# Rescheduling of side work across slots (output transposes, query/key projections, attention diagonals) and splitting of the layer-norm chains by node tile in a two-layer graph megakernel

A Trainium2 kernel in raw Bass, reviewed for correctness before it was run.

## The reference

~~~python
import numpy as np
import jax
import jax.numpy as jnp
def _softmax(x, axis=-1):
    return jax.nn.softmax(x, axis=axis)
def _gelu(x):
    return jax.nn.gelu(x, approximate=True)
def _silu(x):
    return jax.nn.silu(x)
def _sigmoid(x):
    return jax.nn.sigmoid(x)
def _layernorm(x, axis=-1, eps=1e-05):
    m = jnp.mean(x, axis=axis, keepdims=True)
    v = jnp.var(x, axis=axis, keepdims=True)
    return (x - m) / jnp.sqrt(v + eps)
def _scatter_add(tgt, idx, src, axis=0):
    return tgt.at[idx].add(src)
def _segment_sum(src, seg, n):
    return jax.ops.segment_sum(src, seg, n)
kernel_name = 'mk_adj_preln_d2_adj_r2_eddee1'
def setup_inputs(seed: int=0):
    np.random.seed(seed)
    _w = jnp.asarray
    def _rec_inputs():
        import jax
        import jax.numpy as jnp
        _gk = jax.random.key(seed)
        x = -0.0001538 + 1 * jax.random.normal(jax.random.fold_in(_gk, 1), (16, 512, 384), jnp.float32)
        _a = jax.random.bernoulli(jax.random.fold_in(_gk, 2), 0.0078125, (16, 512, 512))
        _af = _a.astype(jnp.float32)
        _af = _af * jax.random.uniform(jax.random.fold_in(_gk, 3), (16, 512, 512), jnp.float32, 0.05, 0.999992)
        adj = _af
        return (x, adj)
    x, adj = _rec_inputs()
    def _L0_gnn_setup():
        import jax, jax.numpy as jnp
        import numpy as np
        B, N, D, H = (8, 512, 384, 12)
        HD = D // H
        def _split_heads(x):
            b, n, _ = x.shape
            return x.reshape(b, n, H, HD).transpose(0, 2, 1, 3)
        key = jax.random.key(seed)
        ks = jax.random.split(key, 10)
        input_graph = jax.random.normal(ks[0], (B, N, D), dtype=jnp.float32)
        u = jax.random.uniform(ks[1], (B, N, N), dtype=jnp.float32)
        keep = jax.random.uniform(ks[2], (B, N, N)) < 0.15
        adj = jnp.where(keep, u, 0.0)
        s = 1.0 / np.sqrt(D)
        Wq = jax.random.normal(ks[3], (D, D), dtype=jnp.float32) * s
        bq = jnp.zeros((D,), dtype=jnp.float32)
        Wk = jax.random.normal(ks[4], (D, D), dtype=jnp.float32) * s
        bk = jnp.zeros((D,), dtype=jnp.float32)
        Wv = jax.random.normal(ks[5], (D, D), dtype=jnp.float32) * s
        bv = jnp.zeros((D,), dtype=jnp.float32)
        beta = jnp.asarray(0.1, dtype=jnp.float32)
        return {'input_graph': input_graph, 'adj': adj, 'Wq': Wq, 'bq': bq, 'Wk': Wk, 'bk': bk, 'Wv': Wv, 'bv': bv, 'beta': beta}
    _L0_gnn_all = _L0_gnn_setup()
    _L0_gnn_in = {k: v for k, v in _L0_gnn_all.items() if k in ('Wq', 'bq', 'Wk', 'bk', 'Wv', 'bv', 'beta')}
    del _L0_gnn_all
    def _L1_gnn_setup():
        import jax, jax.numpy as jnp
        import numpy as np
        LN_EPS = 1e-12
        def _digcn_forward(hidden_state, adjacency_matrix, Wl, bl, Ws, bs, Wr, br, ln_w, ln_b):
            B, S, D = hidden_state.shape
            temper = jnp.asarray(D, jnp.float32) ** 0.5
            i = jnp.arange(S)
            upper = (i[None, :] > i[:, None]).astype(hidden_state.dtype)
            lower = (i[None, :] < i[:, None]).astype(hidden_state.dtype)
            def layer(h, params):
                wl, b_l, ws, b_s, wr, b_r, g, beta = params
                u = jnp.einsum('bid,bjd->bij', h, h) / temper
                a = jax.nn.softmax(u, axis=-1)
                delta = a * adjacency_matrix
                attn = delta / (jnp.sum(delta, axis=-1, keepdims=True) + 1e-10)
                hl = h @ wl.T + b_l
                hs = h @ ws.T + b_s
                hr = h @ wr.T + b_r
                diag_a = jnp.diagonal(attn, axis1=1, axis2=2)
                ctx = jnp.einsum('bij,bjd->bid', attn * upper, hl) + diag_a[..., None] * hs + jnp.einsum('bij,bjd->bid', attn * lower, hr)
                mean = ctx.mean(-1, keepdims=True)
                var = ctx.var(-1, keepdims=True)
                o = (ctx - mean) / jnp.sqrt(var + LN_EPS) * g + beta
                return (jax.nn.relu(o), None)
            out, _ = jax.lax.scan(layer, hidden_state, (Wl, bl, Ws, bs, Wr, br, ln_w, ln_b))
            return out
        key = jax.random.key(seed)
        ks = jax.random.split(key, 6)
        B, S, D, L = (8, 512, 384, 2)
        scale = (1.0 / D) ** 0.5
        hidden_state = jax.random.normal(ks[0], (B, S, D), jnp.float32)
        adjacency_matrix = (jax.random.uniform(ks[1], (B, S, S)) < 0.05).astype(jnp.float32)
        Wl = jax.random.normal(ks[2], (L, D, D), jnp.float32) * scale
        Ws = jax.random.normal(ks[3], (L, D, D), jnp.float32) * scale
        Wr = jax.random.normal(ks[4], (L, D, D), jnp.float32) * scale
        bl = jnp.zeros((L, D), jnp.float32)
        bs = jnp.zeros((L, D), jnp.float32)
        br = jnp.zeros((L, D), jnp.float32)
        ln_w = jnp.ones((L, D), jnp.float32)
        ln_b = jnp.zeros((L, D), jnp.float32)
        return dict(hidden_state=hidden_state, adjacency_matrix=adjacency_matrix, Wl=Wl, bl=bl, Ws=Ws, bs=bs, Wr=Wr, br=br, ln_w=ln_w, ln_b=ln_b)
    _L1_gnn_all = _L1_gnn_setup()
    _L1_gnn_in = {k: v for k, v in _L1_gnn_all.items() if k in ('Wl', 'bl', 'Ws', 'bs', 'Wr', 'br', 'ln_w', 'ln_b')}
    del _L1_gnn_all
    return {'x': x, 'adj': adj, 'L0_gnn_Wq': _L0_gnn_in['Wq'], 'L0_gnn_bq': _L0_gnn_in['bq'], 'L0_gnn_Wk': _L0_gnn_in['Wk'], 'L0_gnn_bk': _L0_gnn_in['bk'], 'L0_gnn_Wv': _L0_gnn_in['Wv'], 'L0_gnn_bv': _L0_gnn_in['bv'], 'L0_gnn_beta': _L0_gnn_in['beta'], 'L1_gnn_Wl': _L1_gnn_in['Wl'], 'L1_gnn_bl': _L1_gnn_in['bl'], 'L1_gnn_Ws': _L1_gnn_in['Ws'], 'L1_gnn_bs': _L1_gnn_in['bs'], 'L1_gnn_Wr': _L1_gnn_in['Wr'], 'L1_gnn_br': _L1_gnn_in['br'], 'L1_gnn_ln_w': _L1_gnn_in['ln_w'], 'L1_gnn_ln_b': _L1_gnn_in['ln_b']}
def reference(x, adj, L0_gnn_Wq, L0_gnn_bq, L0_gnn_Wk, L0_gnn_bk, L0_gnn_Wv, L0_gnn_bv, L0_gnn_beta, L1_gnn_Wl, L1_gnn_bl, L1_gnn_Ws, L1_gnn_bs, L1_gnn_Wr, L1_gnn_br, L1_gnn_ln_w, L1_gnn_ln_b):
    import jax
    import jax.numpy as jnp
    def _L0_gnn_ref(input_graph, adj, Wq, bq, Wk, bk, Wv, bv, beta):
        import jax, jax.numpy as jnp
        import numpy as np
        B, N, D, H = (8, 512, 384, 12)
        HD = D // H
        def _split_heads(x):
            b, n, _ = x.shape
            return x.reshape(b, n, H, HD).transpose(0, 2, 1, 3)
        q = _split_heads(input_graph @ Wq + bq)
        k = _split_heads(input_graph @ Wk + bk)
        v = _split_heads(input_graph @ Wv + bv)
        scores = jnp.einsum('bhqd,bhkd->bhqk', q, k) / jnp.sqrt(jnp.asarray(HD, input_graph.dtype))
        adj_e = adj[:, None, :, :]
        scores = scores + beta * adj_e
        scores = jnp.where(adj_e > 0, scores, jnp.asarray(-9000000000000000.0, scores.dtype))
        probs = jax.nn.softmax(scores, axis=-1)
        out = jnp.einsum('bhqk,bhkd->bhqd', probs, v)
        return out.transpose(0, 2, 1, 3).reshape(input_graph.shape[0], input_graph.shape[1], D)
    def _L1_gnn_ref(hidden_state, adjacency_matrix, Wl, bl, Ws, bs, Wr, br, ln_w, ln_b):
        import jax, jax.numpy as jnp
        import numpy as np
        LN_EPS = 1e-12
        def _digcn_forward(hidden_state, adjacency_matrix, Wl, bl, Ws, bs, Wr, br, ln_w, ln_b):
            B, S, D = hidden_state.shape
            temper = jnp.asarray(D, jnp.float32) ** 0.5
            i = jnp.arange(S)
            upper = (i[None, :] > i[:, None]).astype(hidden_state.dtype)
            lower = (i[None, :] < i[:, None]).astype(hidden_state.dtype)
            def layer(h, params):
                wl, b_l, ws, b_s, wr, b_r, g, beta = params
                u = jnp.einsum('bid,bjd->bij', h, h) / temper
                a = jax.nn.softmax(u, axis=-1)
                delta = a * adjacency_matrix
                attn = delta / (jnp.sum(delta, axis=-1, keepdims=True) + 1e-10)
                hl = h @ wl.T + b_l
                hs = h @ ws.T + b_s
                hr = h @ wr.T + b_r
                diag_a = jnp.diagonal(attn, axis1=1, axis2=2)
                ctx = jnp.einsum('bij,bjd->bid', attn * upper, hl) + diag_a[..., None] * hs + jnp.einsum('bij,bjd->bid', attn * lower, hr)
                mean = ctx.mean(-1, keepdims=True)
                var = ctx.var(-1, keepdims=True)
                o = (ctx - mean) / jnp.sqrt(var + LN_EPS) * g + beta
                return (jax.nn.relu(o), None)
            out, _ = jax.lax.scan(layer, hidden_state, (Wl, bl, Ws, bs, Wr, br, ln_w, ln_b))
            return out
        return _digcn_forward(hidden_state, adjacency_matrix, Wl, bl, Ws, bs, Wr, br, ln_w, ln_b)
    h = jnp.maximum(_layernorm(x, axis=-1), 0.0)
    x = x + _L0_gnn_ref(h, adj, L0_gnn_Wq, L0_gnn_bq, L0_gnn_Wk, L0_gnn_bk, L0_gnn_Wv, L0_gnn_bv, L0_gnn_beta)
    h = jnp.maximum(_layernorm(x, axis=-1), 0.0)
    x = x + _L1_gnn_ref(h, adj, L1_gnn_Wl, L1_gnn_bl, L1_gnn_Ws, L1_gnn_bs, L1_gnn_Wr, L1_gnn_br, L1_gnn_ln_w, L1_gnn_ln_b)
    return x
_drawn_inputs = setup_inputs
def setup_inputs(seed=0):
    import zlib
    import numpy as np
    out = dict(_drawn_inputs(seed))
    spreads = {'L0_gnn_bq': (0.0, 0.681),
     'L0_gnn_bk': (0.0, 0.8),
     'L0_gnn_bv': (0.0, 0.1),
     'L1_gnn_bl': (0.0, 0.1),
     'L1_gnn_bs': (0.0, 0.796),
     'L1_gnn_br': (0.0, 0.1),
     'L1_gnn_ln_w': (1.0, 0.2),
     'L1_gnn_ln_b': (0.0, 0.1)}
    factors = {}
    for name, (base, spread) in spreads.items():
        noise = np.random.default_rng([zlib.crc32(name.encode()), seed]).standard_normal(out[name].shape)
        drawn = base * np.exp(spread * noise) if base else spread * noise
        out[name] = jnp.asarray(drawn.astype(out[name].dtype))
    for name, factor in factors.items():
        out[name] = (out[name] * factor).astype(out[name].dtype)
    return out
~~~

## The kernel before

This version passed the check below.

Parts that the change does not touch are left out, as marked.

~~~python
from contextlib import ExitStack
from math import sqrt
import concourse.bass as bass
from concourse import mybir
F32 = mybir.dt.float32
F16 = mybir.dt.float16
ALU = mybir.AluOpType
ACT = mybir.ActivationFunctionType
P = 128
B, N, D = 16, 512, 384
H = 12
HD = D // H
T = N // P
C = D // P
G = P // HD
UNITS = H * T
STEPS = UNITS // G
LAYERS = 2
PT_RING = 6
SP_RING = 3
W_SCALE = 16.0
SCORE_SCALE = 1.0 / (sqrt(HD) * W_SCALE * W_SCALE)
MASKED = -9000000000000000.0 / SCORE_SCALE
TEMPER = 1.0 / sqrt(D)
LN_EPS, CTX_EPS = 1e-5, 1e-12
BIG = 3.0e38
PACK = 16 * 3 * G
WQ, WK, WV = 0, 1, 2
BV, GAIN1, BETA1 = 0, 7, 8
SPLITS = ((0, 0), (0, 1), (1, 0))
def w_mix(layer, mat):
    return 3 + 3 * layer + mat
def b_mix(layer, mat):
    return 1 + 3 * layer + mat
U_SLOTS = (8.5, 9.5, 10.4, 10.6)
U_EXP_SLOTS = (11, 11, 12, 12)
PER = {"v": T, "qk": 2 * C, "h1": C, "xt": C, "gt": C, "u": LAYERS * T, "pr": LAYERS * 3 * T, "wt": LAYERS * T,
       "cx": LAYERS * T, "ot": C}
def side_work(attending, mixing, ahead, lagging=True):
    out = []
    if attending:
        out += [(0, "v", 0, 0), (1, "v", 0, 1), (3, "v", 0, 2), (5, "v", 0, 3), (6, "qk", 0, 4)]
        out += [(20, "ot", 0, 0), (36, "ot", 0, 1)]
    if lagging:
        out += [(3.5, "ot", -1, 2)]
    if mixing:
        for layer in range(LAYERS):
            s = 20 * layer
            out += [(7, "xt", -1, d) if layer == 0 else (25, "gt", -1, d) for d in range(C)]
            out += [(s + U_SLOTS[t], "u", -1, T * layer + t) for t in range(T)]
            out += [(s + 11 + p * 3 // 4, "pr", -1, 3 * T * layer + p) for p in range(3 * T)]
            out += [(s + 15 + t, "wt", -1, T * layer + t) for t in range(T)]
            out += [(s + 20 + t, "cx", -1, T * layer + t) for t in range(T)]
    if attending:
        out += [(8, "qk", 0, 5)]
    if ahead:
        out += [(18 + 3 * d / 4, "h1", 1, d) for d in range(C)]
        out += [(24, "qk", 1, 0), (24.5, "qk", 1, 1), (44, "qk", 1, 2), (46, "qk", 1, 3)]
    return sorted(out, key=lambda w: w[0])
def banks(work):
    table, last = {}, {}
    for r, (slot, kind, db, k) in enumerate(work):
        bank = (len(work) - 1 - r) % 3
        table[kind, db, k] = (bank, last.get(bank))
        last[bank] = (kind, db, k)
    return table, last
def build(nc, x, adj, weights, rows, cols, beta, out):
    ctx = ExitStack()
    with ctx:
        def sb(name, shape, dt=F32):
            return ctx.enter_context(nc.sbuf_tensor(name, shape, dt))
        def sem(name):
            return ctx.enter_context(nc.semaphore(name))
        w16 = sb("w16", [P, 9, C, 2, D], F16)
        q_pack = sb("q_pack", [3 * HD, H, N], F16)
        k_pack = sb("k_pack", [3 * HD, H, N], F16)
# ... lines 77 to 81 left out
        x2 = sb("x2", [P, T, D])
        xn = sb("xn", [P, T, D])
        maskb = sb("maskb", [P, T, N])
        mask_t = sb("mask_t", [P, N])
# ... lines 86 to 107 left out
        ln_st = sb("ln_st", [P, 4, T, 2, 6])
        ln_mv = sb("ln_mv", [P, 4, T, 2])
        ln_ve = sb("ln_ve", [P, 4, T])
        ln_rs = sb("ln_rs", [P, 4, T])
        minus_half = sb("minus_half", [P, T])
        ps_s = ctx.enter_context(nc.psum_tensor("ps_s", [P, 2, N], F32))
        ps_pt = ctx.enter_context(nc.psum_tensor("ps_pt", [P, 2, N], F32))
        ps_o = ctx.enter_context(nc.psum_tensor("ps_o", [P, N], F32))
        ps_side = ctx.enter_context(nc.psum_tensor("ps_side", [P, 3, N], F32))
# ... lines 117 to 151 left out
        u_weighted = sem("u_weighted")
        u_den = sem("u_den")
        u_inv = sem("u_inv")
        u_norm = sem("u_norm")
        u_diag = sem("u_diag")
        pr_hi = sem("pr_hi")
        pr_lo = sem("pr_lo")
        wt_hi = sem("wt_hi")
        wd_ready = sem("wd_ready")
        ln_stat = [sem(f"ln_stat{k}") for k in range(4)]
        ln_aggr = [sem(f"ln_aggr{k}") for k in range(4)]
        ln_eps = [sem(f"ln_eps{k}") for k in range(4)]
        ln_inv = [sem(f"ln_inv{k}") for k in range(4)]
        ln_out = [sem(f"ln_out{k}") for k in range(4)]
        fin_gain = sem("fin_gain")
        fin_pre = sem("fin_pre")
        fin = sem("fin")
        LN1, LN2, CTX0, CTX1 = range(4)
        NCONST = 4
        def later(i):
            return not isinstance(i, int) or i > 0
        def count(eng, value):
            return value if isinstance(value, int) else eng.to_reg(value)
        def packing(w, m, b):
            if w == 1 and m < 2:
                return (packed[w][m], PACK * b) if later(b) else (first_keys[m], PACK)
            return packed[w][m], PACK * (b + 1)
        def nodes(t):
            return slice(P * t, P * t + P)
        def by_tile(dram, i):
            if isinstance(i, int):
                return dram[i].rearrange("(t p) d -> p t d", p=P)
            return dram[bass.ds(i, 1)].rearrange("o (t p) d -> p (o t) d", p=P)
        PRE, FIRST, SECOND, BODY, LAST, TAIL = "pre", "first", "second", "body", "last", "tail"
        WORK = {PRE: [(0, "h1", 1, d) for d in range(C)] + [(0, "qk", 1, k) for k in range(4)],
                FIRST: side_work(True, False, True, False), SECOND: side_work(True, True, True),
                BODY: side_work(True, True, True), LAST: side_work(True, True, False),
                TAIL: side_work(False, True, False)}
        BEFORE = {FIRST: PRE, SECOND: FIRST, BODY: SECOND, LAST: BODY, TAIL: LAST}
        TABLE = {k: banks(w)[0] for k, w in WORK.items()}
        ENDS = {k: banks(w)[1] for k, w in WORK.items()}
        MIXING, AHEAD = (SECOND, BODY, LAST, TAIL), (FIRST, SECOND, BODY)
        def unit(i, n):
            if n >= 0:
                return (i, n) if isinstance(i, int) and i < B or not isinstance(i, int) else None
            return (i - 1, n + UNITS) if later(i) else None
        def bank_of(phase, kind, db, k):
            return TABLE[phase][kind, db, k][0]
        def pieces(phase, slot, kinds):
            return [w for w in WORK[phase] if int(w[0]) == slot and w[1] in kinds]
        STATS_SLOTS = (39, 40, 41, 43)
        MIX_WEIGHT_SLOTS = (3, 7, 11, 15, 19, 23)
        def stage_of(j):
            return j if j < 2 else 2 + j % 2
        def turn_of(j):
            return 1 if j < 2 else j // 2
        def staged(j):
            if j < 2:
                flat = pt[:, :, :].rearrange("p r n -> p (r n)")[:, j * C * D:(j + 1) * C * D]
            else:
                flat = (u_sb, adj_mix)[j % 2][:, :, :].rearrange("p t n -> p (t n)")[:, 0:C * D]
            return flat.rearrange("p (c d) -> p c d", c=C)
        block = ctx.enter_context(nc.Block())
        @block.tensor
        def _(pe):
# ... lines 217 to 225 left out
            def split_product(dst, left, right, chunks):
                last = None
                terms = [(c, a, b) for c in chunks for a, b in SPLITS]
                for n, (c, a, b) in enumerate(terms):
                    last = nc.tensor.matmul(dst, left(c, a), right(c, b), start=(n == 0),
                                            stop=(n == len(terms) - 1))
                return last
            def turn(dst, src, tiles):
                for j in tiles:
                    last = nc.tensor.transpose(dst[:, nodes(j)], src(j), ident[:, :])
                return last
            def piece(phase, i, kind, db, k):
# ... lines 238 to 250 left out
                elif kind in ("h1", "xt", "gt"):
                    ln = {"h1": LN1, "xt": LN2, "gt": CTX0}[kind]
                    pe.wait_ge(ln_out[ln], T * b + T)
                    last = turn(dst, lambda j: xn[:, j, nodes(k)], range(T))
                elif kind == "u":
# ... lines 256 to 353 left out
        def _(act):
# ... lines 355 to 364 left out
            def take_output(i, m):
                act.wait_ge(pv_done, STEPS * i + T * (m + 1))
                if m > 0 or later(i):
                    act.wait_ge(filled["ot"], C * i + m)
                nc.scalar.activation(o_t[:, :], ps_o[:, :], ACT.Copy).then_inc(o_t_ready, 1)
            def side(phase, i, slot):
                for _, kind, db, k in pieces(phase, slot, ("h1", "qk", "xt", "gt", "pr", "wt")):
# ... lines 372 to 377 left out
                    if kind == "h1":
                        nc.scalar.activation(h1t[:, 0, k, :], src, ACT.Relu).then_inc(h1_hi, 1)
                    elif kind == "xt":
                        nc.scalar.activation(ht[:, 0, k, :], src, ACT.Relu).then_inc(xt_hi, 1)
                    elif kind == "qk":
                        w, m = k % 2, k // 2
# ... lines 384 to 400 left out
                    else:
                        t = k % T
                        nc.scalar.activation(wt[:, 0, :, nodes(t)], src.rearrange("p (c q) -> p c q", c=T),
                                             ACT.Copy).then_inc(wt_hi, 1)
            def exp_mix(b, layer, t):
# ... lines 406 to 442 left out
        def _(dve):
            def mask_scores(i, n):
# ... lines 445 to 447 left out
                if n >= SP_RING or later(i):
                    dve.wait_ge(p_turned, UNITS * i + n - SP_RING + 1)
                due = count(dve, UNITS * i + n + 1)
                dve.wait_ge(consts, NCONST)
                dve.wait_ge(scored, due)
                nc.vector.tensor_tensor_reduce(sp[:, n % SP_RING, :], ps_s[:, n % 2, :], maskb[:, t, :],
                                               -SCORE_SCALE, BIG, ALU.add, ALU.min,
                                               neg_max[:, n:n + 1]).then_inc(masked, 1)
            def make_mask(b, t):
                dve.wait_ge(mask_loaded[t], 16 * (b + 1))
                if t > 0 or later(b):
                    dve.wait_ge(mask_ready, T * b + t)
                nc.vector.tensor_scalar(mask_t[:, :], maskb[:, t, :], 0.0, MASKED, ALU.is_le,
                                        ALU.mult).then_inc(mask_half, 1)
                dve.wait_ge(mask_half, T * b + t + 1)
                nc.vector.scalar_tensor_tensor(out=maskb[:, t, :], in0=maskb[:, t, :], scalar=beta_t[:, 1:2],
                                               in1=mask_t[:, :], op0=ALU.mult, op1=ALU.add).then_inc(mask_ready, 1)
            def normalise_output(i, m):
                n0 = 16 * m
                dve.wait_ge(exped, UNITS * i + n0 + 16)
                nc.vector.reciprocal(rz_att[:, n0:n0 + 16], z_att[:, n0:n0 + 16]).then_inc(rz_ready, 1)
            def stats(ln, src, t, part=0):
                nc.vector.bn_stats(ln_st[:, ln, t, part, :], src).then_inc(ln_stat[ln], 1)
            def aggregate(ln, b):
                parts = 2 if ln == LN2 else 1
                due = count(dve, parts * (T * b + T))
                dve.wait_ge(consts, NCONST)
                dve.wait_ge(ln_stat[ln], due)
                for t in range(T):
                    nc.vector.bn_aggr(ln_mv[:, ln, t, :],
                                      ln_st[:, ln, t, 0:parts, :].rearrange("p a s -> p (a s)")).then_inc(ln_aggr[ln], 1)
            def normalise(ln, b, src):
                dve.wait_ge(ln_inv[ln], b + 1)
                for t in range(T):
                    nc.vector.tensor_scalar(xn[:, t, :], src[:, t, :], ln_mv[:, ln, t, 0:1], ln_rs[:, ln, t:t + 1],
                                            ALU.subtract, ALU.mult).then_inc(ln_out[ln], 1)
            def side(phase, i, slot):
                for _, kind, db, k in pieces(phase, slot, PER):
                    b = i + db
                    src = ps_side[:, bank_of(phase, kind, db, k), :]
                    layer = k // (PER[kind] // LAYERS) if kind in ("u", "pr", "wt", "cx") else 0
                    if kind == "v":
                        if isinstance(b, int) and b == 0 and k == 0:
                            dve.wait_ge(rows_loaded, 16)
                        if later(b) and k == 0:
                            dve.wait_ge(pv_done, STEPS * b)
                        dve.wait_ge(filled["v"], PER["v"] * b + k + 1)
                        nc.vector.scalar_tensor_tensor(out=v_nat[:, k, :], in0=src[:, 0:D], scalar=1.0 / W_SCALE,
                                                       in1=row_t[:, BV, :], op0=ALU.mult,
                                                       op1=ALU.add).then_inc(emptied["v"], 1)
                    elif kind == "qk":
                        w, m = k % 2, k // 2
                        dve.wait_ge(qk_hi, PER["qk"] * b + k + 1)
                        nc.vector.scalar_tensor_tensor(out=qk_split[:, w, 1, :], in0=src, scalar=col16[:, w, m:m + 1],
                                                       in1=qk_split[:, w, 0, :], op0=ALU.add,
                                                       op1=ALU.subtract).then_inc(emptied["qk"], 1)
                    elif kind in ("h1", "xt"):
                        dst, hi = (h1t, h1_hi) if kind == "h1" else (ht, xt_hi)
                        dve.wait_ge(hi, C * b + k + 1)
                        nc.vector.scalar_tensor_tensor(out=dst[:, 1, k, :], in0=src, scalar=0.0, in1=dst[:, 0, k, :],
                                                       op0=ALU.max, op1=ALU.subtract).then_inc(emptied[kind], 1)
                    elif kind == "gt":
# ... lines 510 to 515 left out
                    elif kind == "u":
                        t = k % T
                        dve.wait_ge(filled["u"], PER["u"] * b + k + 1)
                        nc.vector.tensor_scalar(u_sb[:, t, :], src, 1.0, -BIG, ALU.mult, ALU.max,
                                                accum_out=u_stat[:, 0, t:t + 1]).then_inc(emptied["u"], 1)
                        dve.wait_ge(emptied["u"], PER["u"] * b + k + 1)
                        nc.vector.tensor_scalar(u_stat[:, 6, t:t + 1], u_stat[:, 0, t:t + 1], -TEMPER, None,
                                                ALU.mult).then_inc(u_shift, 1)
                    elif kind == "pr":
                        mat, t = (k % (3 * T)) // T, k % T
# ... lines 526 to 529 left out
                        dve.wait_ge(filled["pr"], PER["pr"] * b + k + 1)
                        dst = hf[:, k % 2, :] if mat < 2 else hs[:, t, :]
                        nc.vector.scalar_tensor_tensor(out=dst, in0=src[:, 0:D], scalar=1.0 / W_SCALE,
                                                       in1=row_t[:, b_mix(layer, mat), :], op0=ALU.mult,
                                                       op1=ALU.add).then_inc(emptied["pr"], 1)
                    elif kind == "wt":
                        t = k % T
                        dve.wait_ge(wt_hi, PER["wt"] * b + k + 1)
                        nc.vector.tensor_tensor(wt[:, 1, :, nodes(t)], src.rearrange("p (c q) -> p c q", c=T),
                                                wt[:, 0, :, nodes(t)], ALU.subtract).then_inc(emptied["wt"], 1)
                    elif kind == "cx":
# ... lines 541 to 544 left out
                        dve.wait_ge(filled["cx"], PER["cx"] * b + k + 1)
                        nc.vector.scalar_tensor_tensor(out=xn[:, t, :], in0=hs[:, t, :], scalar=u_stat[:, 5, t:t + 1],
                                                       in1=src[:, 0:D], op0=ALU.mult,
                                                       op1=ALU.add).then_inc(emptied["cx"], 1)
                        dve.wait_ge(emptied["cx"], PER["cx"] * b + k + 1)
                        stats(CTX0 + layer, xn[:, t, :], t)
                    else:
                        dve.wait_ge(rz_ready, C * b + k + 1)
                        if k > 0 or later(b):
                            dve.wait_ge(x_res_ready, C * b + k)
                        dve.wait_ge(filled["ot"], PER["ot"] * b + k + 1)
                        nc.vector.tensor_tensor(o_n[:, :, :].rearrange("p t (g e) -> p (t g) e", g=G),
                                                src.rearrange("p (a e) -> p a e", e=HD),
                                                rz_att[:, 16 * k:16 * k + 16].unsqueeze(2).to_broadcast([P, 16, HD]),
                                                ALU.mult).then_inc(emptied["ot"], 1)
            def between(phase, i, slot):
                mixing, ahead, b = phase in MIXING, phase in AHEAD, i - 1
                if mixing:
                    if slot == 5:
                        dve.wait_ge(x_res_ready, C * b + C)
                        for t in range(T):
                            stats(LN2, x_res[:, t, D - P:D], t, 1)
                    if slot == 5.5:
                        aggregate(LN2, b)
                    if slot == 6:
                        if later(b):
                            dve.wait_ge(fin, T * b)
                        normalise(LN2, b, x_res)
                    for layer in range(LAYERS):
                        s = slot - 20 * layer
                        k0 = PER["u"] * b + T * layer
                        for t in [t for t in range(T) if s == U_EXP_SLOTS[t] + 0.5]:
                            if layer == 0 and t == 0:
                                dve.wait_ge(adj_loaded, 16 * (b + 1))
                            dve.wait_ge(u_exp, k0 + t + 1)
                            nc.vector.tensor_tensor_reduce(u_sb[:, t, :], u_sb[:, t, :], adj_mix[:, t, :], 1.0, 0.0,
                                                           ALU.mult, ALU.add,
                                                           u_stat[:, 2, t:t + 1]).then_inc(u_weighted, 1)
                        if s == 13:
                            dve.wait_ge(u_weighted, k0 + T)
                            nc.vector.scalar_tensor_tensor(out=u_stat[:, 3, :], in0=u_stat[:, 1, :], scalar=1e-10,
                                                           in1=u_stat[:, 2, :], op0=ALU.mult,
                                                           op1=ALU.add).then_inc(u_den, 1)
                            dve.wait_ge(u_den, LAYERS * b + layer + 1)
                            nc.vector.reciprocal(u_stat[:, 4, :], u_stat[:, 3, :]).then_inc(u_inv, 1)
                        if s == 16:
                            for t in range(T):
                                dve.wait_ge(u_norm, k0 + t + 1)
                                nc.vector.tensor_tensor_reduce(mask_t[:, nodes(t)], u_sb[:, t, nodes(t)], ident[:, :], 1.0, 0.0,
                                                               ALU.mult, ALU.add,
                                                               u_stat[:, 5, t:t + 1]).then_inc(u_diag, 1)
                    if slot == 23.5:
                        aggregate(CTX0, b)
                    if slot == 24:
                        normalise(CTX0, b, xn)
                    if slot == 43.5:
                        aggregate(CTX1, b)
                    if slot == 44:
                        normalise(CTX1, b, xn)
                    if slot in (45, 46, 47, 47.5):
                        t = (45, 46, 47, 47.5).index(slot)
                        if t == 0:
                            dve.wait_ge(x2_saved, 16 * (b + 1))
                        dve.wait_ge(fin_pre, T * b + t + 1)
                        nc.vector.scalar_tensor_tensor(out=x2[:, t, :], in0=xn[:, t, :], scalar=0.0,
                                                       in1=x2[:, t, :], op0=ALU.max,
                                                       op1=ALU.add).then_inc(fin, 1)
                if phase != TAIL and slot in STATS_SLOTS:
                    if slot == STATS_SLOTS[0]:
                        dve.wait_ge(x_res_ready, C * i + C - 1)
                    t = STATS_SLOTS.index(slot)
                    stats(LN2, x_res[:, t, 0:D - P], t)
                if phase != TAIL and slot == 8:
                    make_mask(i, T - 1)
                if slot % 16 == 2 and unit(i, slot - 6):
                    before, first = unit(i, slot - 6)
                    normalise_output(before, first // 16)
                if ahead:
                    if slot in range(11, 11 + T):
                        if slot == 11:
                            dve.wait_ge(x1_loaded, 16 * (i + 2))
                        stats(LN1, xn[:, slot - 11, :], slot - 11)
                    if slot == 14.5:
                        aggregate(LN1, i + 1)
                    if slot == 16.5:
                        normalise(LN1, i + 1, xn)
                    if slot in (38, 42, 46):
                        make_mask(i + 1, (slot - 38) // 4)
            def weight_lo(j):
                dve.wait_ge(w_hi, j + 1)
                nc.vector.scalar_tensor_tensor(out=w16[:, j, :, 1, :], in0=staged(j), scalar=W_SCALE,
                                               in1=w16[:, j, :, 0, :], op0=ALU.mult,
                                               op1=ALU.subtract).then_inc(w_lo, 1)
            def iteration(phase, i):
                for n in range(UNITS):
                    if unit(i, n) and n + 1 < UNITS:
                        mask_scores(i, n + 1)
                    elif phase in AHEAD:
                        mask_scores(i + 1, 0)
                    if phase == FIRST and n in MIX_WEIGHT_SLOTS:
                        weight_lo(3 + MIX_WEIGHT_SLOTS.index(n))
                    between(phase, i, n)
                    side(phase, i, n)
                    between(phase, i, n + 0.5)
            dve.wait_ge(const_dma, 32)
            nc.vector.tensor_scalar(col16[:, :, :], col_t[:, 0:2, :], W_SCALE, None, ALU.mult).then_inc(consts, 1)
            nc.vector.tensor_scalar(beta_t[:, 1:2], beta_t[:, 0:1], 1.0 / SCORE_SCALE, None,
                                    ALU.mult).then_inc(consts, 1)
            dve.wait_ge(x1_loaded, 16)
            for t in range(T):
                stats(LN1, xn[:, t, :], t)
            aggregate(LN1, 0)
            normalise(LN1, 0, xn)
            for j in range(3):
                weight_lo(j)
            side(PRE, -1, 0)
            for t in range(T - 1):
                make_mask(0, t)
            mask_scores(0, 0)
            iteration(FIRST, 0)
            iteration(SECOND, 1)
            with dve.Fori(2, B - 1) as i:
                iteration(BODY, i)
            iteration(LAST, B - 1)
            iteration(TAIL, B)
        @block.gpsimd
        def _(pool):
            def inverse_root(ln, b):
                due = count(pool, T * b + T)
                pool.wait_ge(consts, NCONST)
                pool.wait_ge(ln_aggr[ln], due)
                nc.gpsimd.tensor_scalar(ln_ve[:, ln, :], ln_mv[:, ln, :, 1], LN_EPS if ln in (LN1, LN2) else CTX_EPS,
                                        1.0, ALU.add, ALU.mult).then_inc(ln_eps[ln], 1)
                pool.wait_ge(ln_eps[ln], b + 1)
                nc.gpsimd.tensor_tensor(ln_rs[:, ln, :], ln_ve[:, ln, :], minus_half[:, :],
                                        ALU.pow).then_inc(ln_inv[ln], 1)
            def side(phase, i, slot):
                for _, kind, db, k in pieces(phase, slot, ("gt", "pr", "wt", "ot")):
                    b = i + db
                    if kind == "gt":
                        if k % 2 == 0:
                            continue
                        pool.wait_ge(gt_hi, C * b + k + 1)
                        nc.gpsimd.tensor_tensor(ht[:, 1, k, :], hr[:, k % 2, :], ht[:, 0, k, :],
                                                ALU.subtract).then_inc(gt_lo, 1)
                    elif kind == "pr":
                        layer, mat, t = k // (3 * T), (k % (3 * T)) // T, k % T
                        if mat == 2:
                            continue
                        pool.wait_ge(pr_hi, 2 * T * LAYERS * b + 2 * T * layer + T * mat + t + 1)
                        nc.gpsimd.tensor_tensor(h16[:, mat, 1, t, :], hf[:, k % 2, :], h16[:, mat, 0, t, :],
                                                ALU.subtract).then_inc(pr_lo, 1)
                    elif kind == "wt":
                        t = k % T
                        pool.wait_ge(emptied["wt"], PER["wt"] * b + k + 1)
                        for above in range(2):
                            nc.gpsimd.tensor_tensor(wd[:, above, :, t, :], wt[:, :, t, nodes(t)], tri[:, above, :, :],
                                                    ALU.mult).then_inc(wd_ready, 1)
                    else:
                        if k == 0:
                            pool.wait_ge(xr_loaded, 16 * (b + 1))
                        pool.wait_ge(emptied["ot"], C * b + k + 1)
                        nc.gpsimd.tensor_tensor(x_res[:, :, nodes(k)], x_res[:, :, nodes(k)], o_n[:, :, :],
                                                ALU.add).then_inc(x_res_ready, 1)
            def between(phase, i, slot):
                mixing, ahead, b = phase in MIXING, phase in AHEAD, i - 1
                if mixing:
                    for at, ln in ((5, LN2), (23, CTX0), (43, CTX1)):
                        if slot == at:
                            inverse_root(ln, b)
                    for layer in range(LAYERS):
                        if slot == 13 + 20 * layer:
                            due = count(pool, LAYERS * b + layer + 1)
                            pool.wait_ge(consts, NCONST)
                            pool.wait_ge(u_inv, due)
                            for t in range(T):
                                nc.gpsimd.tensor_scalar(u_sb[:, t, :], u_sb[:, t, :], u_stat[:, 4, t:t + 1], 1.0,
                                                        ALU.mult, ALU.mult).then_inc(u_norm, 1)
                    if slot == 44:
                        for t in range(T):
                            pool.wait_ge(ln_out[CTX1], T * b + t + 1)
                            nc.gpsimd.tensor_tensor(xn[:, t, :], xn[:, t, :], row_t[:, GAIN1, :],
                                                    ALU.mult).then_inc(fin_gain, 1)
                            pool.wait_ge(fin_gain, T * b + t + 1)
                            nc.gpsimd.tensor_tensor(xn[:, t, :], xn[:, t, :], row_t[:, BETA1, :],
                                                    ALU.add).then_inc(fin_pre, 1)
                if ahead:
                    if slot == 15:
                        inverse_root(LN1, i + 1)
            def iteration(phase, i):
                for n in range(UNITS):
                    side(phase, i, n)
                    between(phase, i, n)
            nc.gpsimd.memset(ident[:, :], 0.0).then_inc(w_made, 1)
            nc.gpsimd.memset(tri[:, :, :, :], 1.0).then_inc(w_made, 1)
            nc.gpsimd.memset(minus_half[:, :], -0.5).then_inc(w_made, 1)
            pool.wait_ge(w_made, 3)
            nc.gpsimd.affine_select(out=ident[:, :], in_=ident[:, :], compare_op=ALU.not_equal, fill=1.0, base=0,
                                    pattern=[[-1, P]], channel_multiplier=1).then_inc(w_made, 1)
            nc.gpsimd.affine_select(out=tri[:, 0, :, :], in_=tri[:, 0, :, :], compare_op=ALU.is_gt, fill=0.0, base=0,
                                    pattern=[[0, 2], [-1, P]], channel_multiplier=1).then_inc(consts, 1)
            nc.gpsimd.affine_select(out=tri[:, 1, :, :], in_=tri[:, 1, :, :], compare_op=ALU.is_gt, fill=0.0, base=0,
                                    pattern=[[0, 2], [1, P]], channel_multiplier=-1).then_inc(consts, 1)
            pool.wait_ge(w_made, 4)
            inverse_root(LN1, 0)
            for m in range(2):
                pool.wait_ge(emptied["qk"], 2 * m + 2)
                for r, half in enumerate((0, 1, 0)):
                    for g in range(G):
                        nc.gpsimd.dma_start(k_pack[HD * r:HD * r + HD, G * m + g, :],
                                            qk_split[HD * g:HD * g + HD, 1, half, :]).then_inc(first_keys[m], 16)
            iteration(FIRST, 0)
            iteration(SECOND, 1)
            with pool.Fori(2, B - 1) as i:
                iteration(BODY, i)
            iteration(LAST, B - 1)
            iteration(TAIL, B)
        @block.sync
        def _(sp_q):
            def pack(b, k):
                w, m = k % 2, k // 2
                due = count(sp_q, PER["qk"] * b + k + 1)
                sp_q.wait_ge(consts, NCONST)
                sp_q.wait_ge(emptied["qk"], due)
                if later(b):
                    due = count(sp_q, UNITS * (b - 1) + 16 * (m + 1))
                    sp_q.wait_ge(consts, NCONST)
                    sp_q.wait_ge(scored, due)
                dst = q_pack if w == 0 else k_pack
                order = (0, 0, 1) if w == 0 else (0, 1, 0)
                for r, half in enumerate(order):
                    for g in range(G):
                        sp_q.dma_start(dst[HD * r:HD * r + HD, G * m + g, :],
                                       qk_split[HD * g:HD * g + HD, w, half, :]).then_inc(packed[w][m], 16)
            def load_mask(b, t):
                src = by_tile(adj, b)[:, t, :]
                if later(b):
                    due = count(sp_q, UNITS * (b - 1) + 16 * (C - 1) + G * (t + 1))
                    sp_q.wait_ge(consts, NCONST)
                    sp_q.wait_ge(masked, due)
                sp_q.dma_start(maskb[:, t, :], src).then_inc(mask_loaded[t], 16)
            def iteration(phase, i):
                mixing, ahead, b = phase in MIXING, phase in AHEAD, i - 1
                for slot in range(UNITS):
# ... lines 789 to 800 left out
                    if phase != TAIL and slot == 6:
                        src = by_tile(x, i)
                        if mixing:
# ... lines 804 to 807 left out
                            sp_q.wait_ge(consts, NCONST)
                            sp_q.wait_ge(ln_out[LN2], due)
                        sp_q.dma_start(x_res[:, :, :], src).then_inc(xr_loaded, 16)
                    if ahead and slot == 7:
                        src = by_tile(x, i + 1)
# ... lines 813 to 816 left out
                        else:
                            due = count(sp_q, C * (i + 1))
                            sp_q.wait_ge(consts, NCONST)
                            sp_q.wait_ge(filled["h1"], due)
                        sp_q.dma_start(xn[:, :, :], src).then_inc(x1_loaded, 16)
                    if phase != TAIL and slot == 34:
                        src = by_tile(adj, i)
# ... lines 824 to 827 left out
                        else:
                            sp_q.wait_ge(w_lo, 8)
                        sp_q.dma_start(adj_mix[:, :, :], src).then_inc(adj_loaded, 16)
                    if ahead and slot in (35, 39, 43):
                        load_mask(i + 1, (slot - 35) // 4)
# ... lines 833 to 846 left out
            def load_weight(j):
                if j >= 4:
                    sp_q.wait_ge(w_lo, j - 1)
                sp_q.dma_start(staged(j), weights[j].rearrange("(c p) n -> p c n", p=P)).then_inc(
                    w_loaded[stage_of(j)], 16)
            sp_q.dma_start(xn[:, :, :], by_tile(x, 0)).then_inc(x1_loaded, 16)
            sp_q.dma_start(col_t[:, :, :], cols).then_inc(const_dma, 16)
            sp_q.dma_start(beta_t[:, 0:1], beta).then_inc(const_dma, 16)
# ... lines 855 to 872 left out
def kernel(**inputs):
# ... lines 874 to 894 left out
    args = {k: nc.dram_tensor(f"in_{k}", v.shape, _mybir.dt.from_np(v.dtype), kind="ExternalInput").ap()
            for k, v in arrays.items()}
    out = nc.dram_tensor("out_0", (B, N, D), _mybir.dt.float32, kind="ExternalOutput").ap()
# ... lines 898 to 901 left out
~~~

## The change

The change evens out the load per slot so that no engine stalls on a burst. The context layer norms are aggregated, rooted and normalised in two groups: three tiles as soon as they are ready, then the last one. The four diagonal extractions run one per slot instead of all in one slot, and the first layer norm's normalisation is spread over two slots. The query/key projections for the next batch element and the first output transpose move to slots where the side banks are freer.

~~~diff
--- before.py
+++ after.py
@@ -39,9 +39,9 @@
 def side_work(attending, mixing, ahead, lagging=True):
     out = []
     if attending:
         out += [(0, "v", 0, 0), (1, "v", 0, 1), (3, "v", 0, 2), (5, "v", 0, 3), (6, "qk", 0, 4)]
-        out += [(20, "ot", 0, 0), (36, "ot", 0, 1)]
+        out += [(24.5, "ot", 0, 0), (36, "ot", 0, 1)]
     if lagging:
         out += [(3.5, "ot", -1, 2)]
     if mixing:
         for layer in range(LAYERS):
@@ -54,9 +54,9 @@
     if attending:
         out += [(8, "qk", 0, 5)]
     if ahead:
         out += [(18 + 3 * d / 4, "h1", 1, d) for d in range(C)]
-        out += [(24, "qk", 1, 0), (24.5, "qk", 1, 1), (44, "qk", 1, 2), (46, "qk", 1, 3)]
+        out += [(22.5, "qk", 1, 0), (24, "qk", 1, 1), (27, "qk", 1, 2), (45, "qk", 1, 3)]
     return sorted(out, key=lambda w: w[0])
 def banks(work):
     table, last = {}, {}
     for r, (slot, kind, db, k) in enumerate(work):
@@ -166,8 +166,10 @@
         fin_gain = sem("fin_gain")
         fin_pre = sem("fin_pre")
         fin = sem("fin")
         LN1, LN2, CTX0, CTX1 = range(4)
+        MOST, REST = range(T - 1), range(T - 1, T)
+        GROUPS = {LN1: [range(T)], LN2: [range(T)], CTX0: [MOST, REST], CTX1: [MOST, REST]}
         NCONST = 4
         def later(i):
             return not isinstance(i, int) or i > 0
         def count(eng, value):
@@ -467,19 +469,19 @@
                 dve.wait_ge(exped, UNITS * i + n0 + 16)
                 nc.vector.reciprocal(rz_att[:, n0:n0 + 16], z_att[:, n0:n0 + 16]).then_inc(rz_ready, 1)
             def stats(ln, src, t, part=0):
                 nc.vector.bn_stats(ln_st[:, ln, t, part, :], src).then_inc(ln_stat[ln], 1)
-            def aggregate(ln, b):
+            def aggregate(ln, b, tiles=range(T)):
                 parts = 2 if ln == LN2 else 1
-                due = count(dve, parts * (T * b + T))
+                due = count(dve, parts * (T * b + tiles[-1] + 1))
                 dve.wait_ge(consts, NCONST)
                 dve.wait_ge(ln_stat[ln], due)
-                for t in range(T):
+                for t in tiles:
                     nc.vector.bn_aggr(ln_mv[:, ln, t, :],
                                       ln_st[:, ln, t, 0:parts, :].rearrange("p a s -> p (a s)")).then_inc(ln_aggr[ln], 1)
-            def normalise(ln, b, src):
-                dve.wait_ge(ln_inv[ln], b + 1)
-                for t in range(T):
+            def normalise(ln, b, src, tiles=range(T)):
+                dve.wait_ge(ln_inv[ln], len(GROUPS[ln]) * b + 1 + (tiles[0] == T - 1))
+                for t in tiles:
                     nc.vector.tensor_scalar(xn[:, t, :], src[:, t, :], ln_mv[:, ln, t, 0:1], ln_rs[:, ln, t:t + 1],
                                             ALU.subtract, ALU.mult).then_inc(ln_out[ln], 1)
             def side(phase, i, slot):
                 for _, kind, db, k in pieces(phase, slot, PER):
@@ -586,22 +588,22 @@
                                                            in1=u_stat[:, 2, :], op0=ALU.mult,
                                                            op1=ALU.add).then_inc(u_den, 1)
                             dve.wait_ge(u_den, LAYERS * b + layer + 1)
                             nc.vector.reciprocal(u_stat[:, 4, :], u_stat[:, 3, :]).then_inc(u_inv, 1)
-                        if s == 16:
-                            for t in range(T):
+                        if s in range(16, 16 + T):
+                            for t in (s - 16,):
                                 dve.wait_ge(u_norm, k0 + t + 1)
                                 nc.vector.tensor_tensor_reduce(mask_t[:, nodes(t)], u_sb[:, t, nodes(t)], ident[:, :], 1.0, 0.0,
                                                                ALU.mult, ALU.add,
                                                                u_stat[:, 5, t:t + 1]).then_inc(u_diag, 1)
-                    if slot == 23.5:
-                        aggregate(CTX0, b)
-                    if slot == 24:
-                        normalise(CTX0, b, xn)
-                    if slot == 43.5:
-                        aggregate(CTX1, b)
-                    if slot == 44:
-                        normalise(CTX1, b, xn)
+                    for ln, s in ((CTX0, slot - 20), (CTX1, slot - 40)):
+                        if s == 2.5:
+                            aggregate(ln, b, MOST)
+                        if s == 3.5:
+                            aggregate(ln, b, REST)
+                            normalise(ln, b, xn, MOST)
+                        if s == 4:
+                            normalise(ln, b, xn, REST)
                     if slot in (45, 46, 47, 47.5):
                         t = (45, 46, 47, 47.5).index(slot)
                         if t == 0:
                             dve.wait_ge(x2_saved, 16 * (b + 1))
@@ -626,9 +628,11 @@
                         stats(LN1, xn[:, slot - 11, :], slot - 11)
                     if slot == 14.5:
                         aggregate(LN1, i + 1)
                     if slot == 16.5:
-                        normalise(LN1, i + 1, xn)
+                        normalise(LN1, i + 1, xn, range(T // 2))
+                    if slot == 17.5:
+                        normalise(LN1, i + 1, xn, range(T // 2, T))
                     if slot in (38, 42, 46):
                         make_mask(i + 1, (slot - 38) // 4)
             def weight_lo(j):
                 dve.wait_ge(w_hi, j + 1)
@@ -668,16 +672,18 @@
             iteration(LAST, B - 1)
             iteration(TAIL, B)
         @block.gpsimd
         def _(pool):
-            def inverse_root(ln, b):
-                due = count(pool, T * b + T)
+            def inverse_root(ln, b, tiles=range(T)):
+                due = count(pool, T * b + tiles[-1] + 1)
                 pool.wait_ge(consts, NCONST)
                 pool.wait_ge(ln_aggr[ln], due)
-                nc.gpsimd.tensor_scalar(ln_ve[:, ln, :], ln_mv[:, ln, :, 1], LN_EPS if ln in (LN1, LN2) else CTX_EPS,
-                                        1.0, ALU.add, ALU.mult).then_inc(ln_eps[ln], 1)
-                pool.wait_ge(ln_eps[ln], b + 1)
-                nc.gpsimd.tensor_tensor(ln_rs[:, ln, :], ln_ve[:, ln, :], minus_half[:, :],
+                rows_of = slice(tiles[0], tiles[-1] + 1)
+                nc.gpsimd.tensor_scalar(ln_ve[:, ln, rows_of], ln_mv[:, ln, rows_of, 1],
+                                        LN_EPS if ln in (LN1, LN2) else CTX_EPS, 1.0, ALU.add,
+                                        ALU.mult).then_inc(ln_eps[ln], 1)
+                pool.wait_ge(ln_eps[ln], len(GROUPS[ln]) * b + 1 + (tiles[0] == T - 1))
+                nc.gpsimd.tensor_tensor(ln_rs[:, ln, rows_of], ln_ve[:, ln, rows_of], minus_half[:, rows_of],
                                         ALU.pow).then_inc(ln_inv[ln], 1)
             def side(phase, i, slot):
                 for _, kind, db, k in pieces(phase, slot, ("gt", "pr", "wt", "ot")):
                     b = i + db
@@ -708,11 +714,12 @@
                                                 ALU.add).then_inc(x_res_ready, 1)
             def between(phase, i, slot):
                 mixing, ahead, b = phase in MIXING, phase in AHEAD, i - 1
                 if mixing:
-                    for at, ln in ((5, LN2), (23, CTX0), (43, CTX1)):
+                    for at, ln, tiles in ((5, LN2, range(T)), (22, CTX0, MOST), (23, CTX0, REST), (42, CTX1, MOST),
+                                          (43, CTX1, REST)):
                         if slot == at:
-                            inverse_root(ln, b)
+                            inverse_root(ln, b, tiles)
                     for layer in range(LAYERS):
                         if slot == 13 + 20 * layer:
                             due = count(pool, LAYERS * b + layer + 1)
                             pool.wait_ge(consts, NCONST)
~~~

## The check

The check is the build for the chip, then a run in the instruction-level simulator with its race detector on. The run must end, and the outputs must be finite and agree with the reference within bounds. The ways it can end:

A. it passes
B. a data race: two accesses to the same memory (SBUF, PSUM or DRAM) that nothing orders, a PSUM bank conflict among them
C. a semaphore race: a wait that different increments can meet, or an increment or clear that is not ordered with a wait and can change what the wait sees
D. deadlock or hang: instructions wait on each other for ever, whether the build finds the cycle, the simulator stops, or the run times out
E. NaN or inf turns up in an output or on the way
F. wrong values: finite, but they differ from the reference by more than the check allows
G. a read of memory that was never written or still holds another tile's data, or an access out of bounds
H. the build refuses the kernel: no space, an operand or instruction that the hardware rules do not allow, or a check of the builder such as low-precision accumulation
I. the chip stops the program with an error

## The review, before the run

**Least trusted: `mask_t`.** It is both the intermediate of `make_mask` and the discard output of the diagonal reduce.
- `if s in range(16, 16 + T)` with `s = slot - 20 * layer` puts the layer 1 diagonals at slots 36, 37, 38 and 39. Before, all four ran at 36.
- `if slot in (38, 42, 46): make_mask(i + 1, ...)` is unchanged.
- In SECOND and BODY, which both mix and run ahead, slot 38 therefore does two things in one `between` call. The reduce for t=2 writes `mask_t[:, 256:384]`, and `make_mask(i + 1, 0)` then writes all of `mask_t`.
- Between those writes stand only waits on `mask_loaded[0]` and on `mask_ready` at T*(i+1), which the earlier `make_mask(i, 3)` already met. Neither follows the reduce. `u_diag` is presumably first awaited by `cx`, at slot 40.
- At slot 39 the t=3 reduce writes `mask_t[:, 384:512]`, which the second instruction of `make_mask` at slot 38 reads. No wait on the new `mask_ready` lies between.

**Was the old schedule ordered?** Yes, by a chain.
- After the reduces at 36, VectorE emptied `ot` (0,1).
- The next piece on that bank, three places later, is `pr` p=8 at slot 37 (order: ot, pr7, wt1, pr8). TensorE fills it only after `emptied["ot"]`, and VectorE waits for that fill before slot 38.
- Now t=1 runs at 37 and t=2 at 38. What VectorE empties after them is first awaited through fills at slot 38's `side`, which comes after `make_mask`.
- `scored` for unit 39 needs `masked` only for unit 37, which precedes both reduces.

**Does program order on VectorE suffice?** The kernel acts as if it does not.
- `dve.wait_ge(mask_ready, T * b + t)` in `make_mask` protects only a VectorE write of `mask_t` against an earlier VectorE read.
- `dve.wait_ge(fin, T * b)` before `normalise(LN2, ...)` does the same for `xn`.
- The Trainium skill's "VectorE: DVE Perf Modes" says the drain between operations does not make a read-after-write on that engine safe. That does not settle write-after-write.
- In-order execution would still give right values, because the reduce's elementwise output is never read.

**Layer-norm counts.**
- CTX0 and CTX1 have two groups. MOST waits for `ln_stat` and `ln_aggr` at T*b+3, then `ln_eps` and `ln_inv` at 2b+1. REST waits for T*b+4 and 2b+2. GpSimd increments each twice per trip, so they match.
- LN1 halves start at tiles 0 and 2, so `(tiles[0] == T - 1)` adds nothing and both wait for b+1. `ln_out` still totals four.
- Slices of `ln_ve`, `ln_rs` and `ln_mv` for tiles 0–2 and tile 3 are disjoint.

**Order and deadlock.**
- GpSimd at slots 22 and 42 waits for VectorE's 22.5 and 42.5. `cx` t=2 and its statistics precede those, and nothing VectorE needs by then sits later on GpSimd.
- TensorE's `h1` at 18 needs VectorE's 17.5, directly after `side(17)`. This matches the existing distance from `xt` at 7 to `u` at 8.

**Query/key moves.**
- `h1` is done by 19.5, before 22.5.
- `pack(i+1, 2)` at 27 waits for `scored` at UNITS*i+32, so live `q_pack` rows survive. The sync queue stalls only until unit 31 is scored.
- `qk_split` reuse stays behind the `packed` waits.

**Output transpose at 24.5.** `rz_ready` comes from slot 18. The next `take_output` waits for `filled["ot"]`, and statistics at 39 need only two `x_res_ready`. Safe.

**PSUM banks.** `banks` recomputes the rotation and its predecessors from the new list. SECOND and BODY use the same list, so the loop seam agrees. ScalarE and VectorE reads stay ordered by `qk_hi` and the like.

**Numerics.** Per-tile arithmetic is unchanged.

Chances: A 0.18, B 0.73, C 0.02, D 0.03, E 0.005, F 0.015, G 0.005, H 0.01, I 0.005.

Forecast: B.

## The result

The version failed with a data race.

~~~text
RaceCondition: Single-core race (core 0)
WRITE(mask_t) without proper synchronization with prior op WRITE(mask_t) which is DVE instruction #392, but this WRITE is only synchronized with DVE instructions through #389.
Prior Instruction I-8066 : DVE TENSOR_TENSOR_REDUCE wait:S[u_norm]>=6 out=[dt.float32@mask_t_set+128:[[512, 128], [1, 128]], dt.float32@u_stat_set+21:[[28, 128], [1, 1]]] in=[dt.float32@u_sb_set+640:[[2048, 128], [1, 128]], dt.float32@ident_set:[[128, 128], [1, 128]], 0, 1] isa_opcode=174 verify=True op_name=TENSOR_TENSOR_REDUCE rd1_en=True subdim=0 shape=CustomDveShape.TTSS imm2=0.0 row=2 perf_max=0 stateful=False 
Current Instruction I-8081 : DVE TensorScalarPtr wait:S[mask_ready]>=8 out=[dt.float32@mask_t_set:[[512, 128], [1, 512]]] in=[dt.float32@maskb_set:[[2048, 128], [1, 512]], 0, -13033392190830445000] op0=AluOpType.is_le reverse0=False op1=AluOpType.mult reverse1=False apply_transpose=False is_tensor_scalar_addr=False is_scalar_tensor_tensor=False is_tensor_tensor_scan=False negate_second_output=False  update:S[mask_half]++1
~~~

## The repair

A later version passed the same check. Against the failing version:

~~~diff
--- before.py
+++ after.py
@@ -583,20 +583,20 @@
                                                            ALU.mult, ALU.add,
                                                            u_stat[:, 2, t:t + 1]).then_inc(u_weighted, 1)
                         if s == 13:
                             dve.wait_ge(u_weighted, k0 + T)
                             nc.vector.scalar_tensor_tensor(out=u_stat[:, 3, :], in0=u_stat[:, 1, :], scalar=1e-10,
                                                            in1=u_stat[:, 2, :], op0=ALU.mult,
                                                            op1=ALU.add).then_inc(u_den, 1)
                             dve.wait_ge(u_den, LAYERS * b + layer + 1)
                             nc.vector.reciprocal(u_stat[:, 4, :], u_stat[:, 3, :]).then_inc(u_inv, 1)
-                        if s in range(16, 16 + T):
-                            for t in (s - 16,):
+                        if s in (16, 17):
+                            for t in (2 * (s - 16), 2 * (s - 16) + 1):
                                 dve.wait_ge(u_norm, k0 + t + 1)
                                 nc.vector.tensor_tensor_reduce(mask_t[:, nodes(t)], u_sb[:, t, nodes(t)], ident[:, :], 1.0, 0.0,
                                                                ALU.mult, ALU.add,
                                                                u_stat[:, 5, t:t + 1]).then_inc(u_diag, 1)
                     for ln, s in ((CTX0, slot - 20), (CTX1, slot - 40)):
                         if s == 2.5:
                             aggregate(ln, b, MOST)
                         if s == 3.5:
                             aggregate(ln, b, REST)
@@ -626,18 +626,20 @@
                         if slot == 11:
                             dve.wait_ge(x1_loaded, 16 * (i + 2))
                         stats(LN1, xn[:, slot - 11, :], slot - 11)
                     if slot == 14.5:
                         aggregate(LN1, i + 1)
                     if slot == 16.5:
                         normalise(LN1, i + 1, xn, range(T // 2))
                     if slot == 17.5:
                         normalise(LN1, i + 1, xn, range(T // 2, T))
+                    if slot == 38 and mixing:
+                        dve.wait_ge(u_diag, PER["u"] * b + PER["u"])
                     if slot in (38, 42, 46):
                         make_mask(i + 1, (slot - 38) // 4)
             def weight_lo(j):
                 dve.wait_ge(w_hi, j + 1)
                 nc.vector.scalar_tensor_tensor(out=w16[:, j, :, 1, :], in0=staged(j), scalar=W_SCALE,
                                                in1=w16[:, j, :, 0, :], op0=ALU.mult,
                                                op1=ALU.subtract).then_inc(w_lo, 1)
             def iteration(phase, i):
                 for n in range(UNITS):
~~~

## Which parts matter

Each of these was run through the same check:

- only the part of the repair at lines 592 to 593 (from `if s in range(16, 16 + T):`) of the failing version: failed with a data race, as before
- only the part of the repair at lines 635 to 635 (from `if slot in (38, 42, 46):`) of the failing version: deadlocked ("DeadlockException: Deadlock detected! / simulate(): machine quiescent with 9 timeline(s) still parked — deadlock: /   core 0 I-10687: parked on SemWait { wait: SyncWait { sync_type: semaphore, id: 131, ant_name: Some("masked"), wait_mode: sem_ge_imm, wait_value: Some(92), wait_reg: None }, receive_overhead_ns: 0 }")

## Why

**The fault.** The change spreads the four diagonal reduces over four slots: `if s in range(16, 16 + T):` with `for t in (s - 16,):`. With `s = slot - 20 * layer`, layer 1 now runs them at slots 36, 37, 38 and 39 instead of all at 36. Each reduce writes its discarded elementwise output into `mask_t[:, nodes(t)]`. The unchanged line `if slot in (38, 42, 46):` runs `make_mask(i + 1, 0)` at slot 38, and its first instruction writes all of `mask_t`.

**The message in numbers.**
- The prior write waits for `u_norm` >= 6 and writes at `mask_t` offset 128 and `u_stat` offset 21 = 5·4+1, so t = 1. From `k0 + t + 1` = 6, `k0` = 4 = 8·0 + 4·1, which is b = 0, layer 1, slot 37.
- The current write waits for `mask_ready` >= 8 = 4·2 + 0. That is `make_mask(2, 0)`, called at slot 38 with i = 1, in SECOND.
- The prior write is #392, and the later one is ordered only after VectorE instructions through #389.

**Why nothing orders them.** Program order on VectorE does not satisfy the checker. `make_mask` waits for `mask_loaded[0]` and for the previous `mask_ready`; neither follows the reduce. An indirect order can come through a round trip. VectorE empties a side bank, TensorE refills it, and VectorE waits for that fill.
- With all reduces at 36, `ot` was emptied after them and `pr` p=8 refilled its bank. VectorE waited for that at slot 37, before `make_mask`.
- With t = 1 at 37, the banks emptied afterwards are refilled for pieces that VectorE awaits in `side` at slots 38 and 39. `between` at slot 38, with `make_mask`, comes first.

The t = 2 reduce, at slot 38 just before `make_mask`, comes after #392 and so is uncovered too. The t = 3 reduce at slot 39 follows `make_mask`, whose second instruction reads `mask_t`; no run above reports on that pair.

**The repair.** Both parts are needed, as the single-part runs show.
- *The placement alone* puts t = 0, 1 at slot 36 and t = 2, 3 at slot 37. The last two sit where t = 1 sat, and the run still raced. Its message is not printed, so the exact pair is not shown.
- *The wait alone* is `dve.wait_ge(u_diag, PER["u"] * b + PER["u"])` at slot 38, that is 8 for b = 0. In code order VectorE has by then issued four reduces of layer 0 and t = 0, 1, 2 of layer 1, seven increments. The eighth is t = 3 at slot 39, later in the same stream. VectorE waits for its own later instruction.
- The printed parked wait, `masked` >= 92, fits a consequence. `mask_scores(i, 39)` is VectorE's last one before it stops, leaving `masked` at 48 + 40 = 88. `load_mask(2, 2)` needs 48 + 32 + 12 = 92.

Together, all eight increments precede slot 38 in code, so the wait can be met. It also means that every reduce issued before that point has completed before `make_mask` writes. This is a real order on completion, so it cures the race and does not merely silence the check. The `mixing` condition skips FIRST, which has no reduces.

**Not involved.** The layer-norm groups, the LN1 halves, the query/key moves and the move of `ot` to 24.5 stay in the version that passed. The repair's move of layer 0's diagonals to slots 16 and 17 comes with the shared line; whether it matters by itself was not run.

**Unsettled.** The tool's #389 is not tied here to a printed line. The chain that ordered the old schedule is read from the code; the shown fact is that the old version passed.

## On a chip

Not settled. If VectorE's writes land in program order the reported pair is harmless, because the reduce's elementwise output is never read; if a late reduce write landed over `make_mask`'s values before its second instruction read them, 128 columns of that tile's mask would be wrong and so would the attention scores. The Trainium skill's "VectorE: DVE Perf Modes" measures an unsynchronised read after a write on that engine and gives no such measurement for a write after a write, so the in-order case rests on nothing shown.

## The review in hindsight

The review was right in letter, buffer and cause. The deciding step was to ask what had ordered the old schedule and then walk the same chain for the new slots: "What VectorE empties after them is first awaited through fills at slot 38's `side`, which comes after `make_mask`."

It led with the t = 2 reduce at slot 38, while the tool reported t = 1 at slot 37. The quoted step covers both, so this is a difference of emphasis. It also read `dve.wait_ge(mask_ready, T * b + t)` correctly, as evidence that the kernel does not rely on VectorE's program order. No step in it is contradicted by the runs shown.

## What to carry to other kernels

When work moves between slots in a hand-synchronised kernel, list every scratch or discard output it writes and find the accesses to that buffer before and after it on every engine, the same one included; program order did not satisfy the race detector here. An order that exists only through another buffer's empty-and-refill round trip can vanish when an instruction moves by one slot. When adding a wait, count the increments that precede it in code: the same wait deadlocked while one of its increments came later in the waiter's own stream.
